# A change to a kernel

A Trainium2 kernel in raw Bass. Each change is traced through the code before it is run; then its result is given, and at the end why.

## The inputs

The reference program's inputs, by name, type and shape:

~~~text
L0_attn_x: float32 [4, 512, 128]
L0_attn_w_q: float32 [128, 128]
L0_attn_w_k: float32 [128, 128]
L0_attn_w_v: float32 [128, 128]
L0_attn_w_o: float32 [128, 128]
L0_ffn_router_w: float32 [8, 128]
L0_ffn_router_b: float32 [8]
L0_ffn_expert_w: float32 [8, 128, 128]
L0_ffn_expert_b: float32 [8, 128]
L0_c: float32 [4, 128]
L0_wmod: float32 [128, 768]
~~~

## The kernel

This version passes the check below. Parts that the changes do not touch are left out, as marked.

~~~python
from contextlib import ExitStack
import concourse.bass as bass
from concourse import mybir
F32 = mybir.dt.float32
BF16 = mybir.dt.bfloat16
ALU = mybir.AluOpType
ACT = mybir.ActivationFunctionType
AX_X = mybir.AxisListType.X
B, S, D = 4, 512, 128
H, HD, E = 16, 8, 8
P = 128
NT = S // P
G = 4
UB = H // G
NU = B * UB
TU = G * NT
TILES = NU * TU
PARTS = 3
ROWS = PARTS * PARTS * HD
PAD = 96
MROW = 96
SLOT = 2 * HD
EPS = 1e-5
SUMMED = 2
BANKS = ((0,), (1,), (2, 3))
TB = G * len(BANKS)
ST_LAG = 24
PV_LAG = ST_LAG + TU + 3
PV_STEPS = 11
def first_query(j):
    return P * min(j, SUMMED)
def place(j, q):
    return (S - P) * j + q
def bank_step(s):
    n, i = divmod(s, NT)
    return n * len(BANKS) + i if i < len(BANKS) and 0 <= n < NU * G else None
def schedule():
    at = {e: {} for e in ("pe", "act", "dve", "pool", "sp")}
    def put(step, batch, part, **stage):
        for engine, name in stage.items():
            for one in ([name] if isinstance(name, str) else name):
                at[engine].setdefault(step, []).append((one, batch, part))
    period = TILES // B
    for b in range(B):
        r = period * (b - 1) + 9 if b else -40
        put(r - 3, b, 0, dve="ln_stats")
        put(r - 2, b, 0, pool="ln_scale")
        put(r, b, 0, act="ln_apply")
        put(r + 3, b, 0, pe="x_turn")
        put(r + 4, b, 0, act="h_make")
        for n, p in enumerate((5, 7, 13, 15)):
            put(r + p, b, n, pe="project")
            put(r + p + 1, b, n, dve="rotate")
        for x, o in ((0, 9), (1, 17)):
            put(r + o, b, x, pool="rope_add")
            put(r + o + 1, b, x, act="part_one")
            put(r + o + 2, b, x, pool="rest_one")
            put(r + o + 3, b, x, act="part_two")
            put(r + o + 4, b, x, pool="part_three")
            o = o + 1 if b == 0 else o + 7
            put(r + o, b, x, sp="load_one")
            put(r + o + 2, b, x, sp="load_two")
            put(r + o + 4, b, x, sp="load_three")
        v = r + 37 if b else r + 24
        put(v, b, 0, pe="project_v")
        put(v + 1, b, 0, act="v_make")
    for u in range(NU):
        s = TU * (u + 1)
        put(s, u, 0, pool="max_split")
        put(s + 4, u, 0, pe="max_turn")
        put(s + 4, u, 0, act="max_copy")
        put(s + 4, u, 0, sp="max_load")
    for b in range(B):
# ... lines 74 to 80 left out
        put(o, b, 0, pe="n_turn")
# ... lines 82 to 103 left out
                put(o + p, b, x - 1, pe="expert")
        put(o + p + 2, b, E - 1, pe="expert")
        put(o + p + 3, b, 0, dve="finish", sp="store")
    return at
FILLS = ("x_turn", "project", "project_v", "max_turn", "o_turn", "n_turn", "out_project", "route",
         "route_turn", "choice_turn", "spread")
def fill_numbers(pe_stages):
    n, order = {}, 0
    for step in sorted(pe_stages):
        for stage in pe_stages[step]:
            if stage[0] in FILLS:
                n[stage] = order
                order += 1
    return n
def numbers(stages, name):
    n = {}
    for step in sorted(stages):
        for stage in stages[step]:
            if stage[0] == name:
                n[stage[1:]] = len(n)
    return n
def reuse(act_stages, fill):
    read_by = {"ln_apply": "x_turn", "o_copy": "o_turn"}
    before, free = None, {}
    for step in sorted(act_stages):
        for stage in act_stages[step]:
            if stage[0] in read_by:
                if before:
                    free[stage] = fill[before] + 1
                before = (read_by[stage[0]], *stage[1:])
    return free
def adaln_block(nc, x, cT, wmod, w_qk, w_v, w_o, rope, ident, identb, kpad, w_route, b_route, ranks,
                w_experts, b_experts, out):
    at = schedule()
    fill = fill_numbers(at["pe"])
    ln_no = numbers(at["act"], "ln_apply")
    xn_free = reuse(at["act"], fill)
    first, last = min(min(v) for v in at.values()), max(max(v) for v in at.values())
    steps = range(first, last + 1)
    with ExitStack() as ctx:
        def sb(name, shape, dt=F32):
            return ctx.enter_context(nc.sbuf_tensor(name, shape, dt))
        def psum(name):
            return ctx.enter_context(nc.psum_tensor(name, [P, 512], F32))
        def sem(name):
            return ctx.enter_context(nc.semaphore(name))
        ident_s = sb("ident_s", [P, P])
        identb_s = sb("identb_s", [P, P], BF16)
        rope_s = sb("rope_s", [P, 4, S])
        wqk_s = sb("wqk_s", [P, 4, P])
        wv_s = sb("wv_s", [P, P])
        wog = sb("wog", [P, B, P])
# ... lines 156 to 162 left out
        c_s = sb("c_s", [P, B])
        c_e = sb("c_e", [P, B])
        silu = sb("silu", [P, B])
        modc = sb("modc", [P, 4, B])
        gate = sb("gate", [P, B * D])
# ... lines 168 to 173 left out
        hT = sb("hT", [P, 2, S])
        rot = sb("rot", [P, 2, S])
        qk = sb("qk", [P, S])
        part = sb("part", [P, 2, PARTS, S], BF16)
# ... lines 178 to 185 left out
        wmod_s = probs[:, 1, 0, 0:6 * D]
        wo_s = probs[:, 1, 1, 0:P]
        upper = sb("upper", [P, G, S])
# ... lines 189 to 193 left out
        gate_a = onT
# ... lines 195 to 198 left out
        choice = sb("choice", [P, NT, 32])
        choiceb = sb("choiceb", [P, NT, E], BF16)
        hm = sb("hm", [P, 2, S])
        s_ps = [psum(f"s_ps{i}") for i in range(3)]
        t_ps = [psum(f"t_ps{i}") for i in range(2)]
        o_ps, y_ps, side = psum("o_ps"), psum("y_ps"), psum("side")
        sideb = side[:, :].bitcast(BF16)
        side4 = side[:, :].rearrange("p (j c) -> p j c", j=NT)
        in_x = [sem(f"in_x{b}") for b in range(B)]
        in_mod, in_ident, in_qk, in_rope, in_v = (sem(n) for n in ("in_mod", "in_ident", "in_qk", "in_rope", "in_v"))
        in_wo, in_pad, in_moe = sem("in_wo"), sem("in_pad"), sem("in_moe")
        rows_in = [[sem(f"{n}rows_in{i}") for i in range(2)] for n in "qk"]
        max_in = [sem(f"max_in{i}") for i in range(2)]
        stored = sem("stored")
        c_exp, silu_done, mod_made, modc_done, gate_done = (
            sem(n) for n in ("c_exp", "silu_done", "mod_made", "modc_done", "gate_done"))
        fixed_set = sem("fixed_set")
        ln_stats_done, ln_scaled, xn_done = sem("ln_stats_done"), sem("ln_scaled"), sem("xn_done")
        side_full, side_read = sem("side_full"), sem("side_read")
        roped, one_done, rest_done, two_done, three_done = (
            sem(n) for n in ("roped", "one_done", "rest_done", "two_done", "three_done"))
        s_full, max_done, max_parts = (sem(n) for n in ("s_full", "max_done", "max_parts"))
        t_full, exp_done, masked, upper_used, pv_done = (
            sem(n) for n in ("t_full", "exp_done", "masked", "upper_used", "pv_done"))
        o_copied = sem("o_copied")
        lg_done, lg_exp, chosen, weighed = (sem(n) for n in ("lg_done", "lg_exp", "chosen", "weighed"))
        summed, dsum_set = sem("summed"), sem("dsum_set")
        experts_done, y_read, y_done = sem("experts_done"), sem("y_read"), sem("y_done")
        dve_chain, pool_chain = sem("dve_chain"), sem("pool_chain")
        def sums_to(n):
            return n // NT * SUMMED + min(n % NT + 1, SUMMED)
        def unit(n):
            return n // TU, n % TU // NT, n % NT
        def diagonal(u, g):
            a = probs[:, u % 2, g, 0:P]
            return bass.AP(a.tensor, a.offset, [a.ap[0], [place(1, P) - place(0, 0), NT], [1, P]])
        block = ctx.enter_context(nc.Block())
        @block.sync
        def _(sp):
            def token_rows(a, b):
                return a[b].rearrange("(j p) d -> p j d", p=P)
            sp.dma_start(xs[:, 0], token_rows(x, 0)).then_inc(in_x[0], 16)
            sp.dma_start(ident_s[:, :], ident).then_inc(in_ident, 16)
            sp.dma_start(identb_s[:, :], identb).then_inc(in_ident, 16)
            sp.dma_start(wqk_s[:, :, :], w_qk).then_inc(in_qk, 16)
            sp.dma_start(rope_s[:, :, :], rope).then_inc(in_rope, 16)
            sp.dma_start(wv_s[:, :], w_v).then_inc(in_v, 16)
            for i in range(2):
                sp.dma_start(qrows[ROWS:PAD, i, :], kpad[0:PAD - ROWS, :]).then_inc(in_pad, 16)
                sp.dma_start(krows[ROWS:MROW + PARTS, i, :], kpad).then_inc(in_pad, 16)
            sp.dma_start(wo_s, w_o).then_inc(in_wo, 16)
            for b in range(1, B):
                sp.dma_start(xs[:, b], token_rows(x, b)).then_inc(in_x[b], 16)
            for dst, src in ((wr_s[:, :], w_route), (br_s[:, :], b_route), (ranks_s[:, :], ranks),
                             (we_s[:, :, :], w_experts), (be_s[:, :], b_experts)):
                sp.dma_start(dst, src).then_inc(in_moe, 16)
            def load(b, xq, i):
                rows = (qrows, krows)[xq]
                if b >= 2:
                    sp.wait_ge(t_full, TB * UB * (b - 1))
                for j in range(PARTS):
                    r = HD * (PARTS * i + j if xq == 0 else PARTS * j + i)
                    sp.dma_start(rows[r:r + HD, b % 2, :], part[:, xq, i, :]).then_inc(rows_in[xq][b % 2], 16)
            for s in steps:
                for name, b, p in at["sp"].get(s, []):
                    if name == "load_one":
                        sp.wait_ge(one_done, 2 * b + p + 1)
                        load(b, p, 0)
                    if name == "load_two":
                        sp.wait_ge(two_done, 2 * b + p + 1)
                        load(b, p, 1)
                    if name == "load_three":
                        sp.wait_ge(three_done, 2 * b + p + 1)
                        load(b, p, 2)
                    if name == "max_load":
                        sp.wait_ge(side_read, fill["max_turn", b, 0] + 1)
                        h = G * (b % UB)
                        sp.dma_start(qrows[MROW:MROW + PARTS, b // UB % 2, h * S:(h + G) * S],
                                     mturned[:, b % 2, :]).then_inc(max_in[b % 2], 16)
                    if name == "store":
                        sp.wait_ge(y_done, b + 1)
                        sp.dma_start(token_rows(out, b), xs[:, b]).then_inc(stored, 16)
            sp.wait_ge(stored, 16 * B)
        @block.tensor
        def _(pe):
            pe.wait_ge(silu_done, 2)
            for n, j in enumerate((0, 1, 3, 4)):
                pe.matmul(t_ps[0][:, n * B:(n + 1) * B], wmod_s[:, j * D:(j + 1) * D], silu[:, :],
                          start=(n == 0), stop=True, skip_group_check=True)
            for n, j in enumerate((2, 5)):
                for b in range(B):
                    last_mm = pe.matmul(s_ps[n][:, b * D:(b + 1) * D], silu[:, b:b + 1].broadcast_to((P, P)),
                                        wmod_s[:, j * D:(j + 1) * D], start=(b == 0), stop=True,
                                        skip_group_check=True)
            last_mm.then_inc(mod_made, 1)
            def begin(stage):
                if fill[stage]:
                    pe.wait_ge(side_read, fill[stage])
            def turn(src, stage):
                for j in range(NT):
                    mm = pe.transpose(side[:, j * P:(j + 1) * P], src(j), ident_s[:, :])
                mm.then_inc(side_full, 1)
            def side_stage(stage):
                name, b, p = stage
                if name in FILLS:
                    begin(stage)
                if name == "x_turn":
                    pe.wait_ge(in_ident, 32)
                    pe.wait_ge(xn_done, ln_no[b, p] + 1)
                    turn(lambda j: xn[:, j, :], stage)
                if name == "project":
                    pe.wait_ge(in_qk, 16)
                    if p == 0:
                        pe.wait_ge(side_read, fill["x_turn", b, 0] + 1)
                    pe.matmul(side[:, :], wqk_s[:, p, :], hT[:, 0, :], start=True, stop=True).then_inc(side_full, 1)
                if name == "project_v":
                    pe.wait_ge(in_v, 16)
                    for j in range(NT):
                        mm = pe.matmul(side[:, j * P:(j + 1) * P], hT[:, 0, j * P:(j + 1) * P], wv_s[:, :],
                                       start=(j == 0), stop=True, skip_group_check=True)
                    mm.then_inc(side_full, 1)
                if name == "max_turn":
                    pe.wait_ge(max_parts, b + 1)
# ... lines 322 to 325 left out
                    turn(lambda j: osum[:, j * P:(j + 1) * P], stage)
                if name == "n_turn":
                    pe.wait_ge(side_read, fill["o_turn", b, 1] + 1)
                    turn(lambda j: on[:, j].rearrange("p w g d -> p (w g d)"), stage)
                if name == "out_project":
                    pe.wait_ge(side_read, fill["n_turn", b, 0] + 1)
                    pe.wait_ge(gate_done, 2)
                    for j in range(NT):
                        mm = pe.matmul(side[:, j * P:(j + 1) * P], onT[:, j * P:(j + 1) * P], wog[:, b, :],
                                       start=(j == 0), stop=True, skip_group_check=True)
                    mm.then_inc(side_full, 1)
                if name == "route":
                    pe.wait_ge(side_read, fill["x_turn", b, 1] + 1)
                    pe.wait_ge(in_moe, 80)
                    for j in range(NT):
                        mm = pe.matmul(side[32 * j:32 * j + 32, 0:P], wr_s[:, :], hT[:, 1, j * P:(j + 1) * P],
                                       start=True, stop=True)
                    mm.then_inc(side_full, 1)
                if name == "route_turn":
                    pe.wait_ge(side_read, fill["route", b, 0] + 1)
                    pe.transpose(side[:, 0:P], lgT[:, :], ident_s[:, :]).then_inc(side_full, 1)
                if name == "choice_turn":
                    pe.wait_ge(chosen, 2 * b + 2)
                    pe.transpose(side[:, 0:P], choice[:, :, :].rearrange("p j e -> p (j e)"),
                                 ident_s[:, :]).then_inc(side_full, 1)
                if name == "bias":
                    pe.wait_ge(side_read, fill["choice_turn", b, 0] + 1)
                    if b:
                        pe.wait_ge(y_read, b)
                    pe.matmul(y_ps[:, :], choiceT[:, :], be_s[:, :], start=True, stop=False, skip_group_check=True)
                if name == "spread":
                    for j in range(NT):
                        mm = pe.matmul(side[:, j * P:(j + 1) * P], choiceb[:, j, p:p + 1].broadcast_to((P, P)),
                                       identb_s[:, :], start=(j == 0), stop=True, skip_group_check=True)
                    mm.then_inc(side_full, 1)
                if name == "expert":
                    pe.wait_ge(side_read, fill["spread", b, p] + 1)
                    for j in range(NT):
                        mm = pe.matmul(y_ps[:, j * P:(j + 1) * P], hm[:, p % 2, j * P:(j + 1) * P], we_s[:, p, :],
                                       start=False, stop=(p == E - 1), skip_group_check=True)
                    mm.then_inc(experts_done, 1)
            def score(n):
                u, g, j = unit(n)
                b, h = u // UB, G * (u % UB) + g
                if n % (TILES // B) == 0:
                    pe.wait_ge(in_pad, 64)
                    pe.wait_ge(gate_done, 1)
                    for xq in range(2):
                        pe.wait_ge(rows_in[xq][b % 2], 16 * PARTS * PARTS * (b // 2 + 1))
                if n >= 3:
                    if (n - 3) % NT < SUMMED:
                        pe.wait_ge(summed, sums_to(n - 3))
                    else:
                        pe.wait_ge(max_done, n - 2)
                pe.matmul(s_ps[n % 3][:, :], qrows[0:PAD, b % 2, h * S + j * P:h * S + (j + 1) * P],
                          krows[0:PAD, b % 2, h * S:(h + 1) * S], start=True, stop=True).then_inc(s_full, 1)
            def score_turned(n):
                u, g, k = n // TB, n % TB // len(BANKS), n % len(BANKS)
# ... lines 384 to 389 left out
                for j in BANKS[k]:
# ... lines 391 to 395 left out
                    at_col += S - q
                mm.then_inc(t_full, 1)
            after = [j for j in range(NT) if j * P > first_query(j)]
            kinds = [("upper", 0)] + [("values", j) for j in range(NT)] + [("after", j) for j in after]
            products = {i * (PV_STEPS - 1) // (len(kinds) - 1): kind for i, kind in enumerate(kinds)}
            def value_step(n):
                u, i = n // TU, n % TU
                b, w, r = u // UB, u % UB // 2, u % 2
                if i == 0:
                    pe.wait_ge(masked, G * (u + 1))
                    pe.wait_ge(fixed_set, 1)
                    if r == 0 and u >= 2:
                        pe.wait_ge(o_copied, u // 2)
                    if u % UB == 0:
                        pe.wait_ge(side_read, fill["project_v", b, 0] + 1)
                kind, j = products.get(i, (None, 0))
                for g in range(G):
                    rows = slice(32 * g, 32 * g + 32)
                    if kind == "upper":
                        mm = pe.matmul(o_ps[rows, :], ones_w[:, r, :], upper[:, g, :], start=(r == 0), stop=False,
                                       skip_group_check=True)
                        if g == G - 1:
                            mm.then_inc(upper_used, 1)
                    if kind == "after":
                        q = first_query(j)
# ... lines 421 to 427 left out
                if i == max(products):
                    mm.then_inc(pv_done, 1)
            for s in steps:
                if 0 <= s < TILES:
# ... lines 432 to 435 left out
                if 0 <= s - PV_LAG < TILES:
                    value_step(s - PV_LAG)
                for stage in at["pe"].get(s, []):
                    side_stage(stage)
        @block.scalar
        def _(act):
            act.dma_start(c_s[:, :], cT).then_inc(in_mod, 16)
            act.dma_start(wmod_s, wmod).then_inc(in_mod, 16)
            act.wait_ge(in_mod, 32)
            act.activation(c_e[:, :], c_s[:, :], ACT.Exp, scale=-1.0).then_inc(c_exp, 1)
            def side_stage(stage):
                name, b, p = stage
                if name == "ln_apply":
                    n = ln_no[b, p]
                    act.wait_ge(ln_scaled, n + 1)
                    if stage in xn_free:
                        act.wait_ge(side_full, xn_free[stage])
                    for j in range(NT):
                        last_op = act.activation(xn[:, j, :], xs[:, b, j, :], ACT.Identity,
                                                 bias=lnw[:, 2, j:j + 1], scale=lnw[:, 1, j:j + 1])
                    last_op.then_inc(xn_done, 1)
                if name == "h_make":
                    act.wait_ge(modc_done, 1)
                    act.wait_ge(side_full, fill["x_turn", b, p] + 1)
                    act.activation(hT[:, p, :], side[:, :], ACT.Identity, bias=modc[:, 2 * p, b:b + 1],
                                   scale=modc[:, 2 * p + 1, b:b + 1]).then_inc(side_read, 1)
                if name == "part_one":
                    act.wait_ge(roped, 2 * b + p + 1)
                    if b:
                        act.wait_ge(rows_in[p][(b - 1) % 2], 16 * PARTS * PARTS * ((b - 1) // 2 + 1))
                    act.copy(part[:, p, 0, :], qk[:, :]).then_inc(one_done, 1)
                if name == "part_two":
                    act.wait_ge(rest_done, 2 * b + p + 1)
                    act.copy(part[:, p, 1, :], qk[:, :]).then_inc(two_done, 1)
                if name == "v_make":
                    act.wait_ge(side_full, fill["project_v", b, 0] + 1)
                    act.wait_ge(fixed_set, 1)
                    if b >= 2:
                        act.wait_ge(pv_done, UB * (b - 1))
                    src = side[:, :].rearrange("p (j r h d) -> p j r h d", j=NT, r=2, h=8)
                    for r in range(2):
                        last_op = act.copy(vals[:, b % 2, :, 8 * r:8 * r + 8, SLOT * r:SLOT * r + HD], src[:, :, r])
                    last_op.then_inc(side_read, 1)
                if name == "max_copy":
                    act.wait_ge(side_full, fill["max_turn", b, 0] + 1)
                    if b >= 2:
                        act.wait_ge(max_in[b % 2], 16 * (b // 2))
                    act.copy(mturned[:, b % 2, :], sideb[0:PARTS * TU, 0:P]).then_inc(side_read, 1)
                if name == "o_copy":
                    act.wait_ge(pv_done, UB * b + 2 * p + 2)
                    act.wait_ge(side_full, xn_free[stage])
                    act.copy(osum, o_ps[:, :]).then_inc(o_copied, 1)
                if name == "n_copy":
                    act.wait_ge(side_full, fill["n_turn", b, 0] + 1)
                    act.copy(onT[:, :], side[:, :]).then_inc(side_read, 1)
                if name == "route_copy":
                    act.wait_ge(side_full, fill["route", b, 0] + 1)
                    act.copy(lgT[:, :], side[:, 0:P]).then_inc(side_read, 1)
                if name == "route_exp":
                    act.wait_ge(lg_done, b + 1)
                    act.activation(lg[:, 2], lg[:, 1], ACT.Exp).then_inc(lg_exp, 1)
                if name == "choice_copy":
                    act.wait_ge(side_full, fill["choice_turn", b, 0] + 1)
                    act.copy(choiceT[:, :], side[:, 0:P]).then_inc(side_read, 1)
            def sum_tile(n):
                u, g, j = unit(n)
                act.wait_ge(max_done, n + 1)
                if n == 0:
                    act.wait_ge(dsum_set, 1)
                if u >= 2 * UB and n % TU == 0:
                    act.wait_ge(side_read, fill["o_turn", u // UB - 2, 1] + 1)
                later = s_ps[n % 3][:, (j + 1) * P:S]
                act.activation(later, later, ACT.Exp, bias=negmax[:, u % 2, n % TU:n % TU + 1],
                               accum_out=dsum[:, u // UB % 2, u % UB // 2, j, 2 * g + u % 2:2 * g + u % 2 + 1]
                               ).then_inc(summed, 1)
            def exponentials(n):
                u, g, k = n // TB, n % TB // len(BANKS), n % len(BANKS)
                act.wait_ge(t_full, n + 1)
                if n % TB == 0 and u >= 2:
                    act.wait_ge(pv_done, u - 1)
                j, tiles = BANKS[k][0], len(BANKS[k])
                width = S - first_query(j)
                a = probs[:, u % 2, g, place(j, first_query(j)):place(j, S)]
                dst = bass.AP(a.tensor, a.offset, [a.ap[0], [place(1, 0), tiles], [1, width]])
                src = t_ps[n % 2][:, 0:width * tiles].rearrange("p (j q) -> p j q", j=tiles)
                act.activation(dst, src, ACT.Exp).then_inc(exp_done, 1)
# ... lines 522 to 531 left out
        def _(dve):
            chain = [0]
            def link(ins):
                chain[0] += 1
                ins.then_inc(dve_chain, 1)
                dve.wait_ge(dve_chain, chain[0])
            def modulation():
                dve.wait_ge(c_exp, 1)
                link(dve.tensor_scalar(c_e[:, :], c_e[:, :], 1.0, None, ALU.add))
                link(dve.reciprocal(c_e[:, :], c_e[:, :]))
                dve.tensor_tensor(silu[:, :], c_s[:, :], c_e[:, :], ALU.mult).then_inc(silu_done, 2)
                dve.wait_ge(mod_made, 1)
                for n, one in enumerate((0.0, 1.0, 0.0, 1.0)):
                    last_op = dve.tensor_scalar(modc[:, n, :], t_ps[0][:, n * B:(n + 1) * B], one, None, ALU.add)
                last_op.then_inc(modc_done, 1)
            def gates():
                for n, g in enumerate((gate_a, gate)):
                    link(dve.tensor_scalar(rot[:, n, :], s_ps[n][:, :], 0.0, 2.0, ALU.is_ge, ALU.mult))
                    link(dve.tensor_scalar(rot[:, n, :], rot[:, n, :], 1.0, None, ALU.subtract))
                    link(dve.tensor_tensor(g[:, :], s_ps[n][:, :], rot[:, n, :], ALU.mult))
                    link(dve.scalar_tensor_tensor(g[:, :], g[:, :], 0.25, rot[:, n, :], ALU.max, ALU.mult))
                dve.wait_ge(in_wo, 16)
                link(dve.tensor_tensor(wog[:, :, :], gate_a[:, :].rearrange("p (b d) -> p b d", b=B),
                                       wo_s.unsqueeze(1).broadcast_to((P, B, P)), ALU.mult))
                dve.memset(choice[:, :, :], 0.0).then_inc(gate_done, 2)
            def side_stage(stage):
                name, b, p = stage
                if name == "ln_stats":
                    n = ln_no[b, p]
                    if p == 0:
                        dve.wait_ge(in_x[b], 16)
                    for j in range(NT):
                        ins = dve.bn_stats(stats[:, j, :], xs[:, b, j, :])
                    link(ins)
                    if n:
                        dve.wait_ge(ln_scaled, n)
                    for j in range(NT):
                        ins = dve.bn_aggr(mv[:, j, :], stats[:, j, :])
                    ins.then_inc(ln_stats_done, 1)
                    dve.wait_ge(ln_stats_done, n + 1)
                if name == "rotate":
                    dve.wait_ge(in_rope, 16)
                    dve.wait_ge(side_full, fill["project", b, p] + 1)
                    if 2 * b + p // 2:
                        dve.wait_ge(roped, 2 * b + p // 2)
# ... lines 577 to 625 left out
                if name == "finish":
                    dve.wait_ge(experts_done, E * (b + 1))
                    for j in range(NT):
                        ins = dve.scalar_tensor_tensor(hm[:, 0, j * P:(j + 1) * P], y_ps[:, j * P:(j + 1) * P],
                                                       rsmall[:, 3, j:j + 1], gate[:, b * D:(b + 1) * D],
                                                       ALU.mult, ALU.mult)
                    ins.then_inc(y_read, 1)
                    dve.wait_ge(y_read, b + 1)
                    dve.tensor_tensor(xs[:, b], hm[:, 0, :].rearrange("p (j d) -> p j d", j=NT), xs[:, b],
                                      ALU.add).then_inc(y_done, 1)
            def maximum(n):
                u, i = n // TU, n % TU
                dve.wait_ge(s_full, n + 1)
                if i == 0 and u >= 2:
                    dve.wait_ge(max_parts, u - 1)
                dve.tensor_reduce(negmax[:, u % 2, i:i + 1], s_ps[n % 3][:, :], AX_X, ALU.max,
                                  negate=True).then_inc(max_done, 1)
            dve.memset(dsum[:, :, :, :, :], 0.0).then_inc(dsum_set, 1)
            modulation()
            for s in steps:
                if s == first + 1:
                    gates()
                if 0 <= s < TILES:
                    maximum(s)
                for stage in at["dve"].get(s, []):
                    side_stage(stage)
        @block.gpsimd
        def _(pool):
            chain = [0]
            def link(ins):
                chain[0] += 1
                ins.then_inc(pool_chain, 1)
                pool.wait_ge(pool_chain, chain[0])
            def fixed():
                link(pool.memset(minus_half[:, :], -0.5))
            def fixed_values():
                pool.memset(ones_w[:, :, :], 0.0)
                link(pool.memset(vals[:, :, :, :, :], 0.0))
                for r in range(2):
                    at_ones = slice(SLOT * r + HD, SLOT * r + 2 * HD)
                    pool.memset(ones_w[:, r, at_ones], 1.0)
                    for i in range(2):
                        ins = pool.memset(vals[:, i, :, 8 * r:8 * r + 8, at_ones], 1.0)
                ins.then_inc(fixed_set, 1)
            def side_stage(stage):
                name, b, p = stage
                if name == "ln_scale":
                    n = ln_no[b, p]
                    pool.wait_ge(ln_stats_done, n + 1)
                    if n:
                        pool.wait_ge(xn_done, n)
                    link(pool.tensor_scalar(lnw[:, 0, :], mv[:, :, 1], EPS, 1.0, ALU.add, ALU.mult))
                    link(pool.tensor_tensor(lnw[:, 1, :], lnw[:, 0, :], minus_half[:, :], ALU.pow))
                    link(pool.tensor_tensor(lnw[:, 2, :], mv[:, :, 0], lnw[:, 1, :], ALU.mult))
                    pool.tensor_scalar(lnw[:, 2, :], lnw[:, 2, :], -1.0, 0.0, ALU.mult, ALU.add).then_inc(ln_scaled, 1)
                if name == "rope_add":
                    pool.wait_ge(side_read, fill["project", b, 2 * p + 1] + 1)
                    if 2 * b + p:
                        pool.wait_ge(three_done, 2 * b + p)
                    pool.tensor_tensor(qk[:, :], rot[:, 0, :], rot[:, 1, :], ALU.add).then_inc(roped, 1)
                    pool.wait_ge(roped, 2 * b + p + 1)
                if name == "rest_one":
                    pool.wait_ge(one_done, 2 * b + p + 1)
                    pool.tensor_tensor(qk[:, :], qk[:, :], part[:, p, 0, :], ALU.subtract).then_inc(rest_done, 1)
                    pool.wait_ge(rest_done, 2 * b + p + 1)
                if name == "part_three":
                    pool.wait_ge(two_done, 2 * b + p + 1)
                    pool.tensor_tensor(part[:, p, 2, :], qk[:, :], part[:, p, 1, :],
                                       ALU.subtract).then_inc(three_done, 1)
                if name == "max_split":
                    m = mparts[:, b % 2]
                    pool.wait_ge(max_done, TU * (b + 1))
                    if b >= 2:
                        pool.wait_ge(side_full, fill["max_turn", b - 2, 0] + 1)
                    link(pool.tensor_scalar(m[:, 0, :], negmax[:, b % 2, :], 1.0, 0.0, ALU.mult, ALU.add))
                    link(pool.tensor_tensor(mrest[:, :], negmax[:, b % 2, :], m[:, 0, :], ALU.subtract))
                    link(pool.tensor_scalar(m[:, 1, :], mrest[:, :], 1.0, 0.0, ALU.mult, ALU.add))
                    pool.tensor_tensor(m[:, 2, :], mrest[:, :], m[:, 1, :], ALU.subtract).then_inc(max_parts, 1)
            def mask(u, g):
                pool.wait_ge(exp_done, TB * u + len(BANKS) * (g + 1))
                if u and g == 0:
                    pool.wait_ge(upper_used, u)
                d = diagonal(u, g)
                link(pool.affine_select(out=upper[:, g, :].rearrange("p (j q) -> p j q", j=NT), in_=d,
                                        compare_op=ALU.is_ge, fill=0.0, base=-1, pattern=[[0, NT], [-1, P]],
                                        channel_multiplier=1))
                pool.affine_select(out=d, in_=d, compare_op=ALU.is_ge, fill=0.0, base=0,
                                   pattern=[[0, NT], [1, P]], channel_multiplier=-1).then_inc(masked, 1)
            fixed()
            for s in steps:
                if s == -20:
                    fixed_values()
                n = s - ST_LAG - 1
                if 0 <= n < TILES and n % NT == NT - 1:
                    mask(n // TU, n % TU // NT)
                for stage in at["pool"].get(s, []):
                    side_stage(stage)
def kernel(L0_attn_x, L0_attn_w_q, L0_attn_w_k, L0_attn_w_v, L0_attn_w_o, L0_ffn_router_w, L0_ffn_router_b,
# ... lines 724 to 728 left out
    def by_dim(w, swap):
        t = np.asarray(w).reshape(H, HD, D).transpose(2, 1, 0)
        return (t[:, [1, 0, 3, 2, 5, 4, 7, 6]] if swap else t).reshape(D, D)
# ... lines 732 to 763 left out
    for name, a in arrays.items():
        a = np.ascontiguousarray(a)
        held[f"in_{name}"] = a
        args.append(nc.dram_tensor(f"in_{name}", a.shape, mybir.dt.from_np(a.dtype), kind="ExternalInput").ap())
    args.append(nc.dram_tensor("out_0", (B, S, D), F32, kind="ExternalOutput").ap())
# ... lines 769 to 772 left out
~~~

## The check

Each version is built for the chip and then run in the instruction-level simulator with its race detector on. The run must end, and the outputs must be finite and agree with the reference within bounds. A version can fail by a data race, a semaphore race, a deadlock, NaN or inf, wrong values, a read of memory that it has not written, or a refusal by the build. The simulator fills memory that was never written with NaN and refuses most reads of bytes that still belong to an earlier tile. The race detector takes semaphore waits and drains, with what follows from them, as order. Queue order serves between TensorE's matmuls and transposes, except in the row-tile case below; on another engine it does not order a compute instruction's write after an earlier compute instruction's read, whatever the distance. It also counts as data races, when nothing orders them, two engines on one PSUM bank and 32-partition quadrant, reads included; two matmuls from different row tiles of one tiling mode into one bank and quadrant; and two Pool instructions in which different Q7 cores both read or both write the same 16 partitions, the cores being counted from each operand's start partition. A wait on an engine's compute instruction covers its earlier compute instructions. Most reads of SBUF or PSUM bytes last written under another tensor's name are refused, padding included.

## Change 1, to the kernel above

~~~diff
--- before.py
+++ after.py
@@ -49,21 +49,30 @@
         put(r + 3, b, 0, pe="x_turn")
         put(r + 4, b, 0, act="h_make")
         for n, p in enumerate((5, 7, 13, 15)):
-            put(r + p, b, n, pe="project")
-            put(r + p + 1, b, n, dve="rotate")
+            if b:
+                put(r + p, b, n, pe="project")
+                put(r + p + 1, b, n, dve="rotate")
+            else:
+                put(r + 5, b, n, pe="project_first", dve="rotate_first")
+        cutter = "pool" if b else "dve"
         for x, o in ((0, 9), (1, 17)):
-            put(r + o, b, x, pool="rope_add")
+            put(r + o, b, x, **{cutter: "rope_add"})
             put(r + o + 1, b, x, act="part_one")
-            put(r + o + 2, b, x, pool="rest_one")
+            put(r + o + 2, b, x, **{cutter: "rest_one"})
             put(r + o + 3, b, x, act="part_two")
-            put(r + o + 4, b, x, pool="part_three")
-            o = o + 1 if b == 0 else o + 7
+            put(r + o + 4, b, x, **{cutter: "part_three"})
+            o = o + 7 if b else o + 1
             put(r + o, b, x, sp="load_one")
             put(r + o + 2, b, x, sp="load_two")
             put(r + o + 4, b, x, sp="load_three")
-        v = r + 37 if b else r + 24
+        v = r + 37 if b else r + 17
         put(v, b, 0, pe="project_v")
         put(v + 1, b, 0, act="v_make")
+    put(-42, 0, 0, dve="silu")
+    put(-41, 0, 0, dve="modulation")
+    put(-20, 0, 0, pe="gate_make")
+    for g in range(2):
+        put(4 + 4 * g, 0, g, dve="gate")
     for u in range(NU):
         s = TU * (u + 1)
         put(s, u, 0, pool="max_split")
@@ -107,6 +116,7 @@
     return at
 FILLS = ("x_turn", "project", "project_v", "max_turn", "o_turn", "n_turn", "out_project", "route",
          "route_turn", "choice_turn", "spread")
+CUTS = ("rope_add", "rest_one", "part_three")
 def fill_numbers(pe_stages):
     n, order = {}, 0
     for step in sorted(pe_stages):
@@ -203,9 +213,11 @@
         t_ps = [psum(f"t_ps{i}") for i in range(2)]
         o_ps, y_ps, side = psum("o_ps"), psum("y_ps"), psum("side")
         sideb = side[:, :].bitcast(BF16)
+        first_banks = (s_ps[0], s_ps[1], s_ps[2], t_ps[1])
         side4 = side[:, :].rearrange("p (j c) -> p j c", j=NT)
         in_x = [sem(f"in_x{b}") for b in range(B)]
-        in_mod, in_ident, in_qk, in_rope, in_v = (sem(n) for n in ("in_mod", "in_ident", "in_qk", "in_rope", "in_v"))
+        in_c, in_mod, in_ident, in_qk, in_rope, in_v = (
+            sem(n) for n in ("in_c", "in_mod", "in_ident", "in_qk", "in_rope", "in_v"))
         in_wo, in_pad, in_moe = sem("in_wo"), sem("in_pad"), sem("in_moe")
         rows_in = [[sem(f"{n}rows_in{i}") for i in range(2)] for n in "qk"]
         max_in = [sem(f"max_in{i}") for i in range(2)]
@@ -222,6 +234,7 @@
             sem(n) for n in ("t_full", "exp_done", "masked", "upper_used", "pv_done"))
         o_copied = sem("o_copied")
         lg_done, lg_exp, chosen, weighed = (sem(n) for n in ("lg_done", "lg_exp", "chosen", "weighed"))
+        first_made = sem("first_made")
         summed, dsum_set = sem("summed"), sem("dsum_set")
         experts_done, y_read, y_done = sem("experts_done"), sem("y_read"), sem("y_done")
         dve_chain, pool_chain = sem("dve_chain"), sem("pool_chain")
@@ -232,6 +245,22 @@
         def diagonal(u, g):
             a = probs[:, u % 2, g, 0:P]
             return bass.AP(a.tensor, a.offset, [a.ap[0], [place(1, P) - place(0, 0), NT], [1, P]])
+        def cut(engine, name, b, x):
+            if name == "rope_add":
+                if b:
+                    engine.wait_ge(side_read, fill["project", b, 2 * x + 1] + 1)
+                if 2 * b + x:
+                    engine.wait_ge(three_done, 2 * b + x)
+                engine.tensor_tensor(qk[:, :], rot[:, 0, :], rot[:, 1, :], ALU.add).then_inc(roped, 1)
+                engine.wait_ge(roped, 2 * b + x + 1)
+            if name == "rest_one":
+                engine.wait_ge(one_done, 2 * b + x + 1)
+                engine.tensor_tensor(qk[:, :], qk[:, :], part[:, x, 0, :], ALU.subtract).then_inc(rest_done, 1)
+                engine.wait_ge(rest_done, 2 * b + x + 1)
+            if name == "part_three":
+                engine.wait_ge(two_done, 2 * b + x + 1)
+                engine.tensor_tensor(part[:, x, 2, :], qk[:, :], part[:, x, 1, :],
+                                     ALU.subtract).then_inc(three_done, 1)
         block = ctx.enter_context(nc.Block())
         @block.sync
         def _(sp):
@@ -281,16 +310,12 @@
             sp.wait_ge(stored, 16 * B)
         @block.tensor
         def _(pe):
-            pe.wait_ge(silu_done, 2)
+            pe.wait_ge(silu_done, 1)
+            pe.wait_ge(in_mod, 16)
             for n, j in enumerate((0, 1, 3, 4)):
-                pe.matmul(t_ps[0][:, n * B:(n + 1) * B], wmod_s[:, j * D:(j + 1) * D], silu[:, :],
-                          start=(n == 0), stop=True, skip_group_check=True)
-            for n, j in enumerate((2, 5)):
-                for b in range(B):
-                    last_mm = pe.matmul(s_ps[n][:, b * D:(b + 1) * D], silu[:, b:b + 1].broadcast_to((P, P)),
-                                        wmod_s[:, j * D:(j + 1) * D], start=(b == 0), stop=True,
-                                        skip_group_check=True)
-            last_mm.then_inc(mod_made, 1)
+                mm = pe.matmul(t_ps[0][:, n * B:(n + 1) * B], wmod_s[:, j * D:(j + 1) * D], silu[:, :],
+                               start=(n == 0), stop=True, skip_group_check=True)
+            mm.then_inc(mod_made, 1)
             def begin(stage):
                 if fill[stage]:
                     pe.wait_ge(side_read, fill[stage])
@@ -306,6 +331,18 @@
                     pe.wait_ge(in_ident, 32)
                     pe.wait_ge(xn_done, ln_no[b, p] + 1)
                     turn(lambda j: xn[:, j, :], stage)
+                if name == "gate_make":
+                    for bank, j in ((o_ps, 2), (y_ps, 5)):
+                        for i in range(B):
+                            mm = pe.matmul(bank[:, i * D:(i + 1) * D], silu[:, i:i + 1].broadcast_to((P, P)),
+                                           wmod_s[:, j * D:(j + 1) * D], start=(i == 0), stop=True,
+                                           skip_group_check=True)
+                    mm.then_inc(mod_made, 1)
+                if name == "project_first":
+                    pe.wait_ge(in_qk, 16)
+                    pe.wait_ge(side_read, fill["x_turn", b, 0] + 1)
+                    pe.matmul(first_banks[p][:, :], wqk_s[:, p, :], hT[:, 0, :], start=True,
+                              stop=True).then_inc(first_made, 1)
                 if name == "project":
                     pe.wait_ge(in_qk, 16)
                     if p == 0:
@@ -329,7 +366,7 @@
                     turn(lambda j: on[:, j].rearrange("p w g d -> p (w g d)"), stage)
                 if name == "out_project":
                     pe.wait_ge(side_read, fill["n_turn", b, 0] + 1)
-                    pe.wait_ge(gate_done, 2)
+                    pe.wait_ge(gate_done, 1)
                     for j in range(NT):
                         mm = pe.matmul(side[:, j * P:(j + 1) * P], onT[:, j * P:(j + 1) * P], wog[:, b, :],
                                        start=(j == 0), stop=True, skip_group_check=True)
@@ -350,6 +387,7 @@
                                  ident_s[:, :]).then_inc(side_full, 1)
                 if name == "bias":
                     pe.wait_ge(side_read, fill["choice_turn", b, 0] + 1)
+                    pe.wait_ge(gate_done, 2)
                     if b:
                         pe.wait_ge(y_read, b)
                     pe.matmul(y_ps[:, :], choiceT[:, :], be_s[:, :], start=True, stop=False, skip_group_check=True)
@@ -369,7 +407,6 @@
                 b, h = u // UB, G * (u % UB) + g
                 if n % (TILES // B) == 0:
                     pe.wait_ge(in_pad, 64)
-                    pe.wait_ge(gate_done, 1)
                     for xq in range(2):
                         pe.wait_ge(rows_in[xq][b % 2], 16 * PARTS * PARTS * (b // 2 + 1))
                 if n >= 3:
@@ -404,6 +441,7 @@
                 if i == 0:
                     pe.wait_ge(masked, G * (u + 1))
                     pe.wait_ge(fixed_set, 1)
+                    pe.wait_ge(gate_done, 1)
                     if r == 0 and u >= 2:
                         pe.wait_ge(o_copied, u // 2)
                     if u % UB == 0:
@@ -439,9 +477,9 @@
                     side_stage(stage)
         @block.scalar
         def _(act):
-            act.dma_start(c_s[:, :], cT).then_inc(in_mod, 16)
+            act.dma_start(c_s[:, :], cT).then_inc(in_c, 16)
             act.dma_start(wmod_s, wmod).then_inc(in_mod, 16)
-            act.wait_ge(in_mod, 32)
+            act.wait_ge(in_c, 16)
             act.activation(c_e[:, :], c_s[:, :], ACT.Exp, scale=-1.0).then_inc(c_exp, 1)
             def side_stage(stage):
                 name, b, p = stage
@@ -511,6 +549,8 @@
             def exponentials(n):
                 u, g, k = n // TB, n % TB // len(BANKS), n % len(BANKS)
                 act.wait_ge(t_full, n + 1)
+                if n == TB:
+                    act.wait_ge(gate_done, 1)
                 if n % TB == 0 and u >= 2:
                     act.wait_ge(pv_done, u - 1)
                 j, tiles = BANKS[k][0], len(BANKS[k])
@@ -535,27 +575,40 @@
                 chain[0] += 1
                 ins.then_inc(dve_chain, 1)
                 dve.wait_ge(dve_chain, chain[0])
-            def modulation():
-                dve.wait_ge(c_exp, 1)
-                link(dve.tensor_scalar(c_e[:, :], c_e[:, :], 1.0, None, ALU.add))
-                link(dve.reciprocal(c_e[:, :], c_e[:, :]))
-                dve.tensor_tensor(silu[:, :], c_s[:, :], c_e[:, :], ALU.mult).then_inc(silu_done, 2)
-                dve.wait_ge(mod_made, 1)
-                for n, one in enumerate((0.0, 1.0, 0.0, 1.0)):
-                    last_op = dve.tensor_scalar(modc[:, n, :], t_ps[0][:, n * B:(n + 1) * B], one, None, ALU.add)
-                last_op.then_inc(modc_done, 1)
-            def gates():
-                for n, g in enumerate((gate_a, gate)):
-                    link(dve.tensor_scalar(rot[:, n, :], s_ps[n][:, :], 0.0, 2.0, ALU.is_ge, ALU.mult))
-                    link(dve.tensor_scalar(rot[:, n, :], rot[:, n, :], 1.0, None, ALU.subtract))
-                    link(dve.tensor_tensor(g[:, :], s_ps[n][:, :], rot[:, n, :], ALU.mult))
-                    link(dve.scalar_tensor_tensor(g[:, :], g[:, :], 0.25, rot[:, n, :], ALU.max, ALU.mult))
-                dve.wait_ge(in_wo, 16)
-                link(dve.tensor_tensor(wog[:, :, :], gate_a[:, :].rearrange("p (b d) -> p b d", b=B),
-                                       wo_s.unsqueeze(1).broadcast_to((P, B, P)), ALU.mult))
-                dve.memset(choice[:, :, :], 0.0).then_inc(gate_done, 2)
             def side_stage(stage):
                 name, b, p = stage
+                if name == "silu":
+                    dve.wait_ge(c_exp, 1)
+                    link(dve.tensor_scalar(c_e[:, :], c_e[:, :], 1.0, None, ALU.add))
+                    link(dve.reciprocal(c_e[:, :], c_e[:, :]))
+                    dve.tensor_tensor(silu[:, :], c_s[:, :], c_e[:, :], ALU.mult).then_inc(silu_done, 1)
+                if name == "modulation":
+                    dve.wait_ge(mod_made, 1)
+                    for n, one in enumerate((0.0, 1.0, 0.0, 1.0)):
+                        ins = dve.tensor_scalar(modc[:, n, :], t_ps[0][:, n * B:(n + 1) * B], one, None, ALU.add)
+                    ins.then_inc(modc_done, 1)
+                if name == "gate":
+                    dve.wait_ge(mod_made, 2)
+                    g, made = ((gate_a, o_ps), (gate, y_ps))[p]
+                    link(dve.tensor_scalar(hm[:, p, :], made[:, :], 0.0, 2.0, ALU.is_ge, ALU.mult))
+                    link(dve.tensor_scalar(hm[:, p, :], hm[:, p, :], 1.0, None, ALU.subtract))
+                    link(dve.tensor_tensor(g[:, :], made[:, :], hm[:, p, :], ALU.mult))
+                    ins = dve.scalar_tensor_tensor(g[:, :], g[:, :], 0.25, hm[:, p, :], ALU.max, ALU.mult)
+                    if p == 0:
+                        link(ins)
+                        dve.wait_ge(in_wo, 16)
+                        ins = dve.tensor_tensor(wog[:, :, :], gate_a[:, :].rearrange("p (b d) -> p b d", b=B),
+                                                wo_s.unsqueeze(1).broadcast_to((P, B, P)), ALU.mult)
+                    ins.then_inc(gate_done, 1)
+                    dve.wait_ge(gate_done, p + 1)
+                if name == "rotate_first":
+                    dve.wait_ge(in_rope, 16)
+                    dve.wait_ge(first_made, p + 1)
+                    if p >= 2:
+                        dve.wait_ge(roped, 1)
+                    link(dve.tensor_tensor(rot[:, p % 2, :], first_banks[p][:, :], rope_s[:, p, :], ALU.mult))
+                if name in CUTS:
+                    cut(dve, name, b, p)
                 if name == "ln_stats":
                     n = ln_no[b, p]
                     if p == 0:
@@ -641,10 +694,8 @@
                 dve.tensor_reduce(negmax[:, u % 2, i:i + 1], s_ps[n % 3][:, :], AX_X, ALU.max,
                                   negate=True).then_inc(max_done, 1)
             dve.memset(dsum[:, :, :, :, :], 0.0).then_inc(dsum_set, 1)
-            modulation()
+            link(dve.memset(choice[:, :, :], 0.0))
             for s in steps:
-                if s == first + 1:
-                    gates()
                 if 0 <= s < TILES:
                     maximum(s)
                 for stage in at["dve"].get(s, []):
@@ -678,20 +729,8 @@
                     link(pool.tensor_tensor(lnw[:, 1, :], lnw[:, 0, :], minus_half[:, :], ALU.pow))
                     link(pool.tensor_tensor(lnw[:, 2, :], mv[:, :, 0], lnw[:, 1, :], ALU.mult))
                     pool.tensor_scalar(lnw[:, 2, :], lnw[:, 2, :], -1.0, 0.0, ALU.mult, ALU.add).then_inc(ln_scaled, 1)
-                if name == "rope_add":
-                    pool.wait_ge(side_read, fill["project", b, 2 * p + 1] + 1)
-                    if 2 * b + p:
-                        pool.wait_ge(three_done, 2 * b + p)
-                    pool.tensor_tensor(qk[:, :], rot[:, 0, :], rot[:, 1, :], ALU.add).then_inc(roped, 1)
-                    pool.wait_ge(roped, 2 * b + p + 1)
-                if name == "rest_one":
-                    pool.wait_ge(one_done, 2 * b + p + 1)
-                    pool.tensor_tensor(qk[:, :], qk[:, :], part[:, p, 0, :], ALU.subtract).then_inc(rest_done, 1)
-                    pool.wait_ge(rest_done, 2 * b + p + 1)
-                if name == "part_three":
-                    pool.wait_ge(two_done, 2 * b + p + 1)
-                    pool.tensor_tensor(part[:, p, 2, :], qk[:, :], part[:, p, 1, :],
-                                       ALU.subtract).then_inc(three_done, 1)
+                if name in CUTS:
+                    cut(pool, name, b, p)
                 if name == "max_split":
                     m = mparts[:, b % 2]
                     pool.wait_ge(max_done, TU * (b + 1))
@@ -712,9 +751,8 @@
                 pool.affine_select(out=d, in_=d, compare_op=ALU.is_ge, fill=0.0, base=0,
                                    pattern=[[0, NT], [1, P]], channel_multiplier=-1).then_inc(masked, 1)
             fixed()
+            fixed_values()
             for s in steps:
-                if s == -20:
-                    fixed_values()
                 n = s - ST_LAG - 1
                 if 0 <= n < TILES and n % NT == NT - 1:
                     mask(n // TU, n % TU // NT)
~~~

### Trace

1. Diff, hunk by hunk.
 - Schedule: batch 0 gets `project_first`/`rotate_first` at `r + 5`. The `CUTS` stages of batch 0 go to the DVE. `project_v` of batch 0 goes to `r + 17`. New stages are `silu` at -42, `modulation` at -41, `gate_make` at -20, and `gate` at 4 and 8.
 - `CUTS` is added.
 - `first_banks` = s_ps[0], s_ps[1], s_ps[2], t_ps[1]. New semaphores are `in_c` and `first_made`.
 - `cut(engine, ...)` holds the three stages taken out of Pool, over `qk`, `rot`, `part`, `roped`, `one_done`, `rest_done`, `two_done` and `three_done`.
 - PE preamble: only the four modc matmuls into t_ps[0]. `gate_make` writes o_ps and y_ps. `gate_done` waits move to `bias` and `value_step`, and `out_project` now waits for 1 instead of 2.
 - ACT: waits `in_c` instead of `in_mod` 32; `exponentials` at n == TB waits `gate_done` 1.
 - DVE: `modulation()` and `gates()` become stages; gate scratch moves from `rot` to `hm`; the `choice` memset moves forward.
 - Pool: `cut` call; `fixed_values()` runs before the steps.

2. Schedule of batch 0. `r = period * (b - 1) + 9 if b else -40` gives r = -40. The loop `for n, p in enumerate((5, 7, 13, 15))` ignores p for batch 0, because it calls `put(r + 5, b, n, pe="project_first", dve="rotate_first")`. All four pairs therefore stand at step -35, with parts 0, 1, 2, 3 in that order. The cuts go to `r + 9` = -31 (rope_add x=0), -29 (rest_one), -27 (part_three), then -23, -21, -19 for x=1, all on the DVE.

3. DVE start. Before the steps come the `dsum` memset and the linked `choice` memset. Step -43 holds `ln_stats`, -42 `silu`, -41 `modulation`. Does `silu` see c_s landed? ACT waits `in_c` 16 before the Exp that increments `c_exp`, and the DVE waits `c_exp` 1, so the load is ordered. PE then waits `silu_done` 1 and `in_mod` 16, and both operands of the four matmuls exist. `mod_made` reaches 1 and `modulation` reads t_ps[0] after it. Nothing stops here.

4. Up to step -35. Pool runs `fixed` and `fixed_values` with no wait on others except its own link, then `ln_scale` at -42 after `ln_stats_done` 1. ACT `ln_apply` at -40 raises `xn_done`, PE `x_turn` at -37 waits `xn_done` 1, and ACT `h_make` at -36 waits `modc_done` 1 and `side_full` 1, writes hT and raises `side_read`. PE at -35 waits `side_read` for x_turn, then issues four matmuls into four distinct banks, each with `first_made` +1, ending at 4. No PE step here waits on the DVE rotation.

5. DVE at step -35, by hand.
 - Part 0: `dve.wait_ge(first_made, 1)` is met; p < 2, so no `roped` wait; rot[:, 0] is written and linked.
 - Part 1: `first_made` 2 is met; rot[:, 1] is written and linked.
 - Part 2: `first_made` 3 is met, then `if p >= 2: dve.wait_ge(roped, 1)`.
 What raises `roped` to 1 here? Only `cut` does: `engine.tensor_tensor(qk[:, :], rot[:, 0, :], rot[:, 1, :], ALU.add).then_inc(roped, 1)`. For b = 0 the engine is `cutter = "pool" if b else "dve"`, the DVE itself. That stage is at step -31.

6. Can the wait be passed anyway? The step loop emits `for stage in at["dve"].get(s, [])` in ascending s, so the DVE stream has the `roped` wait of part 2 at -35 ahead of the instruction at -31 that would raise it. The Trainium skill's PSUM page says that VectorE's queue is strict FIFO, so the later add cannot move ahead of the wait. The engine would wait for its own later instruction.

7. Is there another source of `roped`? Pool calls `cut(pool, name, b, p)` for b >= 1. There `engine.wait_ge(three_done, 2 * b + x)` asks at least 2, while `three_done` is raised only by `part_three`, which for batch 0 is also on the DVE, at -27 and -19, behind the block. Pool's `rope_add` for batch 1 also waits `side_read` of that batch's projections. So no other engine can raise `roped`.

8. Correctness of reading the schedule: had each part used `r + p`, part 2 would have stood at -27, after rope_add at -31. The printed line has the constant 5, so that reading does not apply. `setdefault(step, []).append` sorts nothing, and the lists are walked by step, so rope_add cannot come first.

9. What the others do while the DVE waits. ACT `part_one` for x=0 waits `roped` 1; SP `load_one` waits `one_done` 1; PE's score(0) waits `rows_in` 144. Pool's first `max_split` waits `max_done`. All halt, so the run cannot end.

10. Remaining places, as possible earlier failures.
 - Moved gate operands: wmod_s and wo_s lie in probs[:, 1]. `exponentials` at n == TB, the first user of probs[:, 1], waits `gate_done` 1, which comes after `mod_made` 2 and after the read of wo_s. That closes the overwrite.
 - `gate_make` on o_ps and y_ps: `value_step` waits `gate_done` 1 and `bias` waits `gate_done` 2, so the DVE reads precede the refill.
 - s_ps and t_ps[1] as projection banks: the first three matmuls touch separate banks from any reader of another; the DVE reads bank p only after `first_made` p + 1, while PE writes bank p + 1 or later. No bank conflict arises.
 - `mod_made` and `first_made` are raised by PE alone, and `gate_done` by the DVE alone, so no foreign increment mixes in.
 - Operand legality: each rotation takes one PSUM input and one SBUF input; `gate` likewise has one PSUM input per instruction. The matmul outputs are at most 512 fp32, within one bank.
 - `fill_numbers` has no batch 0 `project`, and `cut` skips that lookup under `if b:`, so no missing key there.

11. Left-out lines of `side_stage`, `value_step`, `score_turned`, `schedule` and `kernel` cannot alter the DVE order of steps -35 and -31, which is fully printed. Forecast: the DVE should stop at `rotate_first` part 2 on `roped` 1, on every schedule, before any attention tile. The data accesses printed ahead of that point are ordered, so a hang is met first.

Verdict before the run: it deadlocks (chance of passing: 2 in 100).

### Result

The version deadlocked.

~~~text
DeadlockException: Deadlock detected!
simulate(): machine quiescent with 9 timeline(s) still parked — deadlock:
  Core 0: PL waits for DVE, DVE waits for PL.
  Core 0: PL is stuck at I-4266 (EventSemaphore, just before kernel.py:728): ln_stats_done (Sem126) is 1 and must be >= 2. DVE I-3322 (BNStatsAggregate, kernel.py:622) would add 1, but comes 36 instructions after I-3264, where DVE is stuck; 6 more instructions would add to it.
  Core 0: DVE is stuck at I-3264 (TensorTensor, kernel.py:609): roped (Sem131) is 0 and must be >= 1. PL I-4284 (TensorTensor, kernel.py:254) would add 1, but comes 10 instructions after I-4266, where PL is stuck; 7 more instructions would add to it.
  Core 0: PE is stuck at I-262 (EventSemaphore, just before kernel.py:417): qrows_in0 (Sem113) is 0 and must be >= 144. SP I-72 (DMACopy, kernel.py:290) would add 16, but SP is stuck at it; 17 more instructions would add to it.
  Core 0: ACT is stuck at I-2342 (TensorCopy, kernel.py:504): roped (Sem131) is 0 and must be >= 1. PL I-4284 (TensorTensor, kernel.py:254) would add 1, but comes 10 instructions after I-4266, where PL is stuck; 7 more instructions would add to it.
  Core 0: SP is stuck at I-72 (DMACopy, kernel.py:290): one_done (Sem132) is 0 and must be >= 1. ACT I-2342 (TensorCopy, kernel.py:504) would add 1, but ACT is stuck at it; 7 more instruc
~~~

## Trying a fix

Steps 5 and 6 found it: DVE's I-3264 is part 2 of `rotate_first`, parked on `roped` 1. The message names Pool's I-4284, a batch 1 `rope_add`, yet the needed add is DVE's own at -31. Parts 2 and 3 must follow that add.

~~~diff
--- before.py
+++ after.py
@@ -54,5 +54,6 @@
                 put(r + p + 1, b, n, dve="rotate")
             else:
-                put(r + 5, b, n, pe="project_first", dve="rotate_first")
+                put(r + 5, b, n, pe="project_first")
+                put(r + p + 1, b, n, dve="rotate_first")
         cutter = "pool" if b else "dve"
         for x, o in ((0, 9), (1, 17)):
~~~

The rotations now stand at -34, -32, -26 and -24, with `rope_add` at -31 and -23, so each wait on `roped` follows its increment. The four early projections stay. Their banks hold data longer, but score(0) waits for rows that follow every rotation. The left-out lines, above all the users of `hm` and the waits in `score_turned`, could still hide a second fault; the printed handovers look ordered. Chance of passing: 88 in 100.

The patched version passed the check.

The run confirms that the order is now possible and that the check passes, not how a chip behaves, since the patched version was not run on one. The patch cures the fault: the wait on `roped` stays, and its increment now comes first. It gives up rotating all four parts together at -35. Parts 0 and 1 needed no move; by the printed lines, putting only parts 2 and 3 after the add at -31 and before the one at -23 would also do, though that was not run.

## Why change 1 failed

The deciding rule is an engine's own code order: a wait cannot be met by an increment that stands later in the same stream. It comes from the printed step loop and the Trainium skill's strict FIFO queue for VectorE, so a chip would hang too.

In the original kernel `rope_add` ran on Pool, another engine, and `rotate` part 2 came on the DVE at -26, after the add's step. The wait there kept part 2 from overwriting `rot` before the add had read it.

The trace in hindsight. The forecast was right, and by the real cause. Steps 2, 5 and 6 decided it, and step 7 correctly shut out Pool as a rescuer.

Step 9 is false on where Pool halts: "Pool's first `max_split` waits `max_done`". `max_split` stands at 16; the message has Pool stopped earlier, at `ln_stats_done` 1 of 2. Batch 1's `ln_scale` stands at 7. The outcome is unchanged.

Step 10 is also wrong in saying that `gate` has one PSUM input per instruction: only its first and third instructions read `made`, and the others have no PSUM input. None has more than one, so its conclusion stands.

Step 9's other stops match the message: ACT at `roped` 1, SP at `one_done` 1, PE at 144 (16 × 3 × 3). The failing run stopped before it could test step 10's closures of the probs, o_ps and y_ps accesses; the patched version carries the same lines for them and passed. The deciding steps rest on printed lines.

To carry over. When a stage moves to another engine or step, list each wait on a semaphore that the stage raises or waits for, and check that enough increments come earlier in the waiting engine's own stream, or from another engine or a DMA that can reach them while the wait is unmet.
